# A change to a kernel

A Trainium2 kernel in raw Bass. Each change is traced through the code before it is run; then its result is given, and at the end why.

## The inputs

From the reference program:

~~~python
kernel_name = 'mk_xattn_ffn_d2_seqx_r4_3944a2'
~~~

The reference program's inputs, by name, type and shape:

~~~text
x: float32 [64, 128, 256]
ctx_768: float32 [64, 128, 192]
mask_BxS2_bf1: bool [64, 128]
L0_xattn_Wq: float32 [256, 256]
L0_xattn_Wk: float32 [192, 256]
L0_xattn_Wv: float32 [192, 256]
L0_xattn_Wo: float32 [256, 256]
L0_ffn_w_switch: float32 [256, 8]
L0_ffn_b_switch: float32 [8]
L0_ffn_w1: float32 [8, 256, 1024]
L0_ffn_b1: float32 [8, 1024]
L0_ffn_w2: float32 [8, 1024, 256]
L0_ffn_b2: float32 [8, 256]
L1_xattn_Wq: float32 [256, 256]
L1_xattn_bq: float32 [256]
L1_xattn_Wk: float32 [192, 256]
L1_xattn_bk: float32 [256]
L1_xattn_Wv: float32 [192, 256]
L1_xattn_bv: float32 [256]
L1_xattn_W1: float32 [256, 512]
L1_xattn_b1: float32 [512]
L1_xattn_W2: float32 [512, 256]
L1_xattn_b2: float32 [256]
L1_ffn_ew: float32 [6, 3]
L1_ffn_act_w: float32 [6]
L1_ffn_We: float32 [20, 256, 256]
L1_ffn_be: float32 [20, 256]
L1_ffn_Wq: float32 [6, 256, 256]
L1_ffn_Wk: float32 [6, 256, 256]
L1_ffn_Wv: float32 [6, 256, 256]
L1_ffn_Wo: float32 [6, 256, 256]
L1_ffn_ln_g: float32 [256]
L1_ffn_ln_b: float32 [256]
~~~

## The kernel

This version passes the check below. Parts that the changes do not touch are left out, as marked.

~~~python
from contextlib import ExitStack
import numpy as np
import concourse.bass as bass
from concourse import mybir
F32 = mybir.dt.float32
BF16 = mybir.dt.bfloat16
U8 = mybir.dt.uint8
U32 = mybir.dt.uint32
ALU = mybir.AluOpType
ACT = mybir.ActivationFunctionType
AX = mybir.AxisListType
P = 128
PAIR = 2
# ... lines 14 to 33 left out
NODES, MAX_PREV, CELL_HEADS = 6, 5, 8
KINDS = 5
# ... lines 36 to 41 left out
def fuse_load(eng, io, fused, n, early):
    c, k, edge = fused[n]
    r = n % len(early["late"])
    weT, we = early["late"][r]
    eng.dma_start(weT, half_rows(io["edgesT"][edge])).then_inc(early["late_in"][r], 16)
    eng.dma_start(we, half_rows(io[("L1_ffn_Wq", "L1_ffn_Wk", "L1_ffn_Wv")[k]][c])).then_inc(early["late_in"][r], 16)
def cell_plan():
    plan, at = [], 0
    for c in range(NODES):
        n = min(c + 1, MAX_PREV)
        plan.append(dict(edge=(at + n - 1, at, at + n // 2), src=(c - 1, c - n, c - n + n // 2)))
        at += n
    return plan
def fused_weights(plan):
    return [(c, k, plan[c]["edge"][k]) for c in range(NODES) for k in (TO_Q, TO_K, TO_V)]
def unfold(table, jobs):
# ... lines 58 to 71 stand in the diff
def counted(order, test):
    n, at = 0, {}
    for name, j in order:
        if test(name):
            n += 1
            at[name, j] = n
    return at
FIRST_PE_ORDER = """
K:1 T0.1:3 S1:2 Tx:1 A:3 r.n:6 Q:1 O:3 T1.0:2 T0.0:2 S0:1 V:1 L:5 Tn:4 T1.1:2
"""
FIRST_DVE_ORDER = """
r.oh:5 S0.i0:1 K^:0 S0.i1:1 S1.x0:1 Tx^:0 S1.x1:1 S1.x3:1 S1.i0:1 A^:2 r.n^:5 S1.x2:1 S1.i1:1 Q^:0 S1.i3:1
O^:2 S0.i3:1 S1.i2:1 st1:2 S0.i2:1 S0.x0:0 S0.x1:0 S0.x3:0 V^:0 L^:4 r.sh:4 mk:-1 st:-1 S0.x2:0 Tn^:3
"""
FIRST_ACT_ORDER = """
S1.e1:1 S1.e3:1 S1.e2:1 T1^0:1 T1^1:1 T0^0:1 T0^1:1 S0.e0:0 S0.e1:0 S0.e3:0 r.ex:4 T1^2:1 S0.e2:0 T1^3:1
T0^3:1 T0^2:1 S1.e0:0
"""
# ... lines 90 to 112 stand in the diff
    CAP = int(CAP_FACTOR * B * T / E)
    JOBS = B // PAIR
    W2 = PAIR * T
    X_RING, ROW_RING, GROUP = 4, 6, 4
    MASK_JOBS, SENDS, RING = 4, 3, 3
    plan = cell_plan()
    fused = fused_weights(plan)
    SCALE = 1.0 / np.sqrt(D // CELL_HEADS)
    PAIRS_OF_HEADS = D // 32
    ends = sorted({*range(GROUP - 1, JOBS, GROUP), JOBS - 3, JOBS - 1})
    group_at = {j: k for k, j in enumerate(ends)}
    group_of = [sum(e < j for e in ends) for j in range(JOBS)]
    tiles_of = [(PAIR * (ends[k - 1] + 1 if k else 0), PAIR * (ends[k] + 1)) for k in range(len(ends))]
    def routed(order):
        return [(n, j) for n, j in order if not n.startswith("r.") or j in group_at]
    def masked(order):
# ... lines 129 to 136 stand in the diff
        return n[0] == "S"
    def slots(n):
        return range(2 * int(n[-1]), 2 * int(n[-1]) + 2)
    n_prod = counted(on_pe, lambda n: not is_turn(n) and not is_round(n))
    n_turn = counted([(f"{n[:-2]}^{r}", j) for n, j in on_pe if is_turn(n) for r in slots(n)], lambda n: True)
    n_score = counted([(f"{n}.{r}", j) for n, j in on_pe if is_round(n) for r in range(ROWS)], lambda n: True)
    n_max = counted(on_dve, lambda n: is_round(n) and n[-2] == "x")
    n_inv = counted(on_dve, lambda n: is_round(n) and n[-2] == "i")
    n_used = counted(on_dve, lambda n: n[-1] == "^")
# ... lines 146 to 149 left out
    for n, j in on_pe:
# ... lines 151 to 157 left out
    rounds = [(n, j) for n, j in on_pe if is_round(n)]
    round_before = dict(zip(rounds[1:], rounds))
    def rows(ap, j):
        return ap.rearrange("(g b) t d -> g t b d", b=PAIR)[j]
    with ExitStack() as es:
        def sb(name, shape, dt=F32):
            return es.enter_context(nc.sbuf_tensor("a_" + name, [P] + shape, dt))
        def sem(name):
            return es.enter_context(nc.semaphore("a_" + name))
        wq, wk, wv, wo = (sb(n, [2, D]) for n in ("wq", "wk", "wv", "wo"))
        wsw, bsw = sb("wsw", [2, E]), sb("b_switch", [E])
        xt = sb("x", [X_RING, PAIR, D])
        xn, xT = sb("xn", [PAIR, D]), sb("xT", [2, W2])
        ct = sb("ctxT", [2, 2, W2])
        mku, mkb = sb("mask_u8", [2, MASK_JOBS * W2], U8), sb("mask_add", [2, MASK_JOBS * W2], BF16)
        one_row = sb("one_row", [P], BF16)
# ... lines 174 to 180 stand in the diff
        oT, xn1T = sb("oT", [2, W2]), sb("xn1T", [2, W2])
        xn1 = sb("xn1", [ROW_RING, PAIR, D])
        i8, before = sb("iota_less_E", [E]), sb("tokens_before", [B + 1, E])
        lg = sb("logits", [2 * PAIR * GROUP, E])
        weT, we = sb("edgeT", [RING, 2, D]), sb("edge_w", [RING, 2, D])
        zero = weT[:, 0].rearrange("p c n -> p (c n)")
        ew, aw, be, row5, fw, fb = (cell[n] for n in ("ew", "aw", "be", "row5", "w", "b"))
        e, pb, oh, at = (sb(n, [PAIR * GROUP, E]) for n in ("exp", "gate_probs", "one_hot", "place"))
        mx, pm = sb("mx", [PAIR * GROUP]), sb("pm", [B])
        route, pos, kept = (sb(n, [PAIR * GROUP]) for n in ("route", "pos", "kept"))
        S = [es.enter_context(nc.psum_tensor(f"a_scores{r}", [P, 4, T], F32)) for r in range(ROWS)]
        M = [es.enter_context(nc.psum_tensor(f"a_product{r}", [P, 4, T], F32)) for r in range(BANKS)]
        wq_in, wk_in, wv_in, wo_in, wsw_in, bsw_in = (sem(f"{n}_in") for n in ("wq", "wk", "wv", "wo", "wsw", "b_switch"))
        m_in = [sem(f"mask_in{p}") for p in range(2)]
        v_zeroed, ones_made, mask_made = sem("v_zeroed"), sem("ones_made"), sem("mask_made")
        small_in = sem("small_in")
        job_in = [sem(f"fuse_in{r}") for r in range(RING)]
        w1_in = sem("expert_w1_in")
        x_in, x1_out = ([sem(f"{n}{p}") for p in range(X_RING)] for n in ("x_in", "x1_out"))
        c_in, xn1_out = ([sem(f"{n}{p}") for p in range(2)] for n in ("ctx_in", "xn1_out"))
        sent = [sem(f"sent{p}") for p in range(SENDS)]
        prod, prod_used = sem("product_made"), sem("product_used")
        sco, max_made, exp_made, inv_made, norm_made = \
            sem("scores_made"), sem("max_made"), sem("exp_made"), sem("inv_made"), sem("norm_made")
        turned, pT_made = sem("turned_made"), sem("pT_made")
        xn_made, x1_made, xn1_made = sem("xn_made"), sem("x1_made"), sem("xn1_made")
        stat, var_made, veps_made, rstd_made = \
            ([sem(f"{n}{i}") for i in range(2)] for n in ("stats_made", "var_made", "veps_made", "rstd_made"))
        zero_made, buf_zeroed = sem("zero_made"), sem("buf_zeroed")
        step, shifted, exped, hot, slots_made = \
            sem("vector_step"), sem("shifted"), sem("exped"), sem("one_hot"), sem("slots_made")
# ... lines 212 to 215 left out
        block = es.enter_context(nc.Block())
        def halves(a):
            return a.rearrange("(c p) n -> p c n", p=P)
        @block.sync
        def _(sp):
            def fuse_load(n):
                c, k, edge = fused[n]
                sp.dma_start(weT[:, n % RING], halves(io["edgesT"][edge])).then_inc(job_in[n % RING], 16)
                sp.dma_start(we[:, n % RING], halves(io[("L1_ffn_Wq", "L1_ffn_Wk", "L1_ffn_Wv")[k]][c])).then_inc(job_in[n % RING], 16)
            def load(j):
# ... lines 226 to 228 left out
                sp.dma_start(xt[:, j % X_RING], rows(x, j)).then_inc(x_in[j % X_RING], 16)
                if j >= 2:
                    sp.wait_ge(prod, max(n_prod["K", j - 2], n_prod["V", j - 2]))
                sp.dma_start(ct[:, j % 2], halves(ctx[j])).then_inc(c_in[j % 2], 16)
            def store(j):
                sp.wait_ge(x1_made, j + 1)
                sp.dma_start(rows(scratch["x1"], j), xt[:, j % X_RING]).then_inc(x1_out[j % X_RING], 16)
# ... lines 236 to 238 left out
                sp.dma_start(rows(scratch["xn1"], j), xn1[:, j % ROW_RING]).then_inc(xn1_out[j % 2], 16)
# ... lines 240 to 243 left out
            sp.dma_start(wv[:], halves(io["L0_xattn_Wv_rows"])).then_inc(wv_in, 16)
            sp.dma_start(wo[:], halves(io["L0_xattn_Wo"])).then_inc(wo_in, 16)
            load(1)
            sp.wait_ge(zero_made, 1)
            parts = buf.rearrange("(n p r) d -> n p (r d)", p=P, r=512 // D)
# ... lines 249 to 251 left out
            for j in range(2, JOBS):
                load(j)
                if j % MASK_JOBS == 0 and j + MASK_JOBS < JOBS:
# ... lines 255 to 259 left out
                    sp.dma_start(aw[:], io["L1_ffn_act_w"].partition_broadcast(P)).then_inc(small_in, 16)
                    sp.dma_start(be[:], io["be_cols"]).then_inc(small_in, 16)
                    sp.dma_start(row5[:], io["L1_ffn_be"][plan[-1]["edge"][0]].partition_broadcast(P)).then_inc(small_in, 16)
                if j == 12:
                    sp.wait_ge(buf_zeroed, 16 * parts.shape[0])
# ... lines 265 to 271 stand in the diff
                store(j)
            for n in range(RING, FUSED_FIRST):
# ... lines 274 to 279 stand in the diff
            for p in range(2):
                sp.wait_ge(xn1_out[p], 16 * (JOBS // 2))
        @block.gpsimd
        def _(pool):
            def rsqrt(i, j):
                pool.wait_ge(var_made[i], j + 1)
                nc.gpsimd.tensor_tensor(veps[:, i, j % 2], mv[:, i, j % 2, :, 1], cst[:, C_EPS5:C_EPS5 + 2], ALU.add).then_inc(veps_made[i], 1)
                pool.wait_ge(veps_made[i], j + 1)
                nc.gpsimd.tensor_tensor(rstd[:, i, j % 2], veps[:, i, j % 2], cst[:, C_HALF:C_HALF + 2], ALU.pow).then_inc(rstd_made[i], 1)
            def normal(src, dst, i, j, made):
                pool.wait_ge(rstd_made[i], j + 1)
                for b in range(PAIR):
                    k = nc.gpsimd.tensor_scalar(dst[:, b], src[:, b], mv[:, i, j % 2, b, 0:1], rstd[:, i, j % 2, b:b + 1],
                                                ALU.subtract, ALU.mult)
                k.then_inc(made, 1)
            last_slot = pool.to_reg(E * CAP - 1)
            nc.gpsimd.memset(zero, 0.0).then_inc(zero_made, 1)
            nc.gpsimd.memset(va[:], 0.0).then_inc(v_zeroed, 1)
            pool.wait_ge(consts_in, 16)
            for n, j in on_pool:
                if is_round(n):
# ... lines 301 to 303 left out
                    nc.gpsimd.tensor_tensor(p, p, rinv[:, j % 2, b, r].unsqueeze(2).broadcast_to([P, 4, T]),
                                            ALU.mult).then_inc(norm_made, 1)
# ... lines 306 to 313 left out
                elif n == "nm1":
                    if j >= ROW_RING:
                        p = j - ROW_RING
                        pool.wait_ge(xn1_out[p % 2], 16 * (p // 2 + 1))
                        pool.wait_ge(sent[p % SENDS], 16 * PAIR * (p // SENDS + 1))
                    normal(xt[:, j % X_RING], xn1[:, j % ROW_RING], 1, j, xn1_made)
                elif n == "put":
# ... lines 321 to 323 left out
                    if j == 0:
                        pool.wait_ge(buf_zeroed, 16 * (E * CAP * D // (512 * P)))
                    if j >= SENDS:
                        pool.wait_ge(sent[j % SENDS], 16 * PAIR * (j // SENDS))
                    for b in range(PAIR):
                        g = PAIR * j + b
                        nc.gpsimd.indirect_dma_start(
                            out=buf, out_offset=bass.IndirectOffsetOnAxis(ap=keep["slots"][:, g:g + 1], axis=0),
                            in_=xn1[:, j % ROW_RING, b], in_offset=None, bounds_check=last_slot, oob_is_err=False,
# ... lines 333 to 340 stand in the diff
            act.dma_start(wk[:], halves(io["L0_xattn_Wk_rows"])).then_inc(wk_in, 16)
            act.dma_start(wq[:], halves(io["L0_xattn_Wq"])).then_inc(wq_in, 16)
            act.dma_start(mku[:, 0], mask[0:2 * MASK_JOBS].rearrange("b t -> (b t)").partition_broadcast(P)).then_inc(m_in[0], 16)
            act.dma_start(wsw[:], halves(io["L0_ffn_w_switch"])).then_inc(wsw_in, 16)
            act.dma_start(bsw[:], io["L0_ffn_b_switch"].partition_broadcast(P)).then_inc(bsw_in, 16)
            act.wait_ge(consts_in, 16)
# ... lines 347 to 364 left out
        def _(dve):
            V = nc.vector
            t_step = Tally()
            def product(n, j):
                dve.wait_ge(prod, n_prod[n[:-1], j])
                return bank(n, j)[:].rearrange("p a t -> p (a t)").rearrange("p (u w) -> p u w", w=W2)
# ... lines 371 to 380 left out
            def chain(i):
                i.then_inc(step, 1)
                dve.wait_ge(step, t_step.up())
            for r in range(ROWS):
                V.memset(one_row[32 * r:32 * r + 32], 0.0)
            dve.wait_ge(consts_in, 16)
            chain(V.memset(before[:, 0], 0.0))
# ... lines 388 to 390 left out
            chain(V.tensor_scalar(i8[:], cst[:, C_IOTA:C_IOTA + E], float(E), None, ALU.subtract))
            dve.wait_ge(v_zeroed, 1)
            for n, j in on_dve:
                s, o = j % X_RING, j % 2
                if is_round(n):
# ... lines 396 to 399 left out
                    else:
                        dve.wait_ge(exp_made, n_exp[f"S{b}.e{r}", j])
                        V.reciprocal(rinv[:, o, b, r], rsum[:, o, b, r]).then_inc(inv_made, 1)
                elif n == "mk":
                    g = j // MASK_JOBS
                    dve.wait_ge(m_in[g % 2], 16 * (g // 2 + 1))
                    V.tensor_scalar(mkb[:, g % 2], mku[:, g % 2], 1.0, NEG, ALU.subtract, ALU.mult).then_inc(mask_made, 1)
# ... lines 407 to 409 left out
                elif n == "Tx^":
                    V.tensor_copy(xT[:], product(n, j)).then_inc(prod_used, 1)
                elif n == "Q^":
                    V.tensor_scalar(qT[:, o], product(n, j), 0.25, None, ALU.mult).then_inc(prod_used, 1)
                elif n == "K^":
                    m = product(n, j)
                    V.tensor_scalar(kE[:, o], m, cst[:, C_EVEN:C_EVEN + 1], None, ALU.mult)
                    V.tensor_scalar(kO[:, o], m, cst[:, C_ODD:C_ODD + 1], None, ALU.mult).then_inc(prod_used, 1)
# ... lines 418 to 422 left out
                elif n == "A^":
                    V.tensor_copy(oT[:], product(n, j)).then_inc(prod_used, 1)
                elif n == "O^":
# ... lines 426 to 428 left out
                elif n == "st1":
                    dve.wait_ge(x1_made, j + 1)
                    statistics(xt[:, s], 1, j)
                elif n == "Tn^":
                    V.tensor_copy(xn1T[:], product(n, j)).then_inc(prod_used, 1)
                elif n[0] == "F":
# ... lines 435 to 437 left out
                    V.tensor_scalar(fw[:, c, k], m, ew[:, c, k:k + 1], SCALE if k == TO_Q else 1.0,
                                    ALU.mult, ALU.mult).then_inc(prod_used, 1)
                elif n[0] == "B":
                    c, k, edge = fused[int(n[1:-1])]
                    V.tensor_scalar(fb[:, c, k], product(n, j)[:, 0, 0:2], ew[:, c, k:k + 1], SCALE if k == TO_Q else 1.0,
                                    ALU.mult, ALU.mult).then_inc(prod_used, 1)
                elif n == "L^":
                    dve.wait_ge(bsw_in, 16)
# ... lines 446 to 451 stand in the diff
                    w = t1 - t0
                    def over_e(a):
                        return a[:, 0:w].unsqueeze(2).broadcast_to([P, w, E])
                    def over_t(a):
                        return a.unsqueeze(1).broadcast_to([P, w, E])
                    if n == "r.sh":
                        dve.wait_ge(prod_used, n_used["L^", j])
                        l0 = t0 % (2 * PAIR * GROUP)
                        chain(V.tensor_reduce(mx[:, 0:w], lg[:, l0:l0 + w], AX.X, ALU.max))
                        V.tensor_tensor(pb[:, 0:w], lg[:, l0:l0 + w], over_e(mx), ALU.subtract).then_inc(shifted, 1)
                    elif n == "r.oh":
                        dve.wait_ge(exped, g + 1)
                        chain(V.tensor_reduce(mx[:, 0:w], e[:, 0:w], AX.X, ALU.add))
                        chain(V.reciprocal(mx[:, 0:w], mx[:, 0:w]))
                        chain(V.tensor_tensor(pb[:, 0:w], e[:, 0:w], over_e(mx), ALU.mult))
                        chain(V.tensor_reduce(pm[:, t0:t1], pb[:, 0:w], AX.X, ALU.max))
                        chain(V.tensor_tensor(oh[:, 0:w], pb[:, 0:w], over_e(pm[:, t0:t1]), ALU.is_equal))
                        chain(V.tensor_tensor(at[:, 0:w], oh[:, 0:w], over_t(i8[:]), ALU.mult))
                        chain(V.tensor_reduce(route[:, 0:w], at[:, 0:w], AX.X, ALU.min))
                        chain(V.tensor_tensor(oh[:, 0:w], over_t(i8[:]), over_e(route), ALU.is_equal))
                        for t in range(w):
                            k = V.tensor_tensor(before[:, t0 + t + 1], before[:, t0 + t], oh[:, t], ALU.add)
                            if t < w - 1:
                                chain(k)
                        k.then_inc(hot, 1)
                    else:
                        m = product(n, j).rearrange("p u w -> p (u w)")
                        V.tensor_tensor(at[:, 0:w], m[:, 0:w * E].rearrange("p (t e) -> p t e", e=E), oh[:, 0:w],
                                        ALU.mult).then_inc(prod_used, 1)
                        dve.wait_ge(prod_used, n_used[n, j])
                        chain(V.tensor_reduce(pos[:, 0:w], at[:, 0:w], AX.X, ALU.add))
                        V.tensor_scalar(kept[:, 0:w], pos[:, 0:w], float(CAP), OUT_OF_BOUNDS, ALU.is_gt, ALU.mult)
                        chain(V.tensor_scalar(route[:, 0:w], route[:, 0:w], float(CAP), float(E * CAP - 1), ALU.mult, ALU.add))
                        chain(V.tensor_tensor(pos[:, 0:w], pos[:, 0:w], route[:, 0:w], ALU.add))
# ... lines 486 to 494 stand in the diff
            T_ = nc.tensor
            pe.wait_ge(consts_in, 16)
            pe.wait_ge(ones_made, 1)
            def landed(n, j):
                pe.wait_ge(prod_used, n_used[n + "^", j])
# ... lines 500 to 509 left out
            def product(n, j):
                return free_bank(n + "^", j)[:].rearrange("p a t -> p (a t)").rearrange("p (u w) -> p u w", w=W2)
            def turn_rows(m, src):
                for b in range(PAIR):
                    for u in range(2):
                        i = T_.transpose(m[:, u, b * T:(b + 1) * T], src[:, b, u * P:(u + 1) * P], ident)
# ... lines 516 to 521 left out
            def project_rows(m, w, src):
                for b in range(PAIR):
                    for k in range(2):
                        i = T_.matmul(m[:, b, 0:w.shape[2]], src[:, k, b * T:(b + 1) * T], w[:, k], start=k == 0, stop=k == 1)
                return i
            for n, j in on_pe:
                o = j % 2
                if is_round(n):
                    b = int(n[1])
                    pe.wait_ge(mask_made, j // MASK_JOBS + 1)
                    for r in range(ROWS):
# ... lines 533 to 536 left out
                        off = (PAIR * (j % MASK_JOBS) + b) * T
                        T_.matmul(S[r][:], one_row[g],
                                  mkb[g, j // MASK_JOBS % 2, off:off + T].unsqueeze(1).broadcast_to([32, 4, T]),
# ... lines 540 to 542 left out
                    for k in range(4):
                        u, w = k // 2, (kE, kO)[k % 2]
                        for r in range(ROWS):
                            g = slice(32 * r, 32 * r + 32)
                            i = T_.matmul(S[r][:, k], qT[g, o, u, b * T:(b + 1) * T], w[g, o, u, b * T:(b + 1) * T],
# ... lines 548 to 558 left out
                elif n == "A":
                    m = product(n, j)
                    landed("V", j)
                    for b in range(PAIR):
                        for k in range(4):
                            u = k // 2
                            for r in range(ROWS):
                                pe.wait_ge(pT_made, n_pT[f"T{b}^{r}", j]) if k == 0 else None
                                v = va[:, o, b, 4 * u + r, 2 * (k % 2):2 * (k % 2) + 2].rearrange("t i f -> t (i f)")
                                i = T_.matmul(m[32 * r:32 * r + 32, u, b * T:(b + 1) * T], v, pT[:, b, r, k],
# ... lines 569 to 573 left out
                elif n == "Tn":
                    pe.wait_ge(xn1_made, j + 1)
                    turn_rows(product(n, j), xn1[:, j % ROW_RING]).then_inc(prod, 1)
                elif n == "Q":
                    landed("Tx", j)
                    pe.wait_ge(wq_in, 16)
                    project(product(n, j), wq, xT).then_inc(prod, 1)
# ... lines 581 to 588 left out
                elif n == "O":
                    landed("A", j)
                    pe.wait_ge(wo_in, 16)
                    project_rows(product(n, j), wo, oT).then_inc(prod, 1)
                elif n == "L":
                    landed("Tn", j)
                    pe.wait_ge(wsw_in, 16)
                    project_rows(product(n, j), wsw, xn1T).then_inc(prod, 1)
                elif n == "r.n":
# ... lines 598 to 601 left out
                    T_.matmul(m, cst[:, C_TRI:C_TRI + P], oh[:, 0:t1 - t0], start=True, stop=False)
                    T_.matmul(m, cst[:, C_ONE:C_ONE + P], before[:, t0:t1], start=False, stop=True).then_inc(prod, 1)
# ... lines 604 to 608 left out
                elif n[0] == "B":
                    c, k, edge = fused[int(n[1:])]
                    m = product(n, j)[:, 0]
                    pe.wait_ge(small_in, 64)
                    for o in range(2):
                        for h in range(2):
                            i = T_.matmul(m[:, o:o + 1], we[:, int(n[1:]) % RING, h, o * P:(o + 1) * P], be[:, h, edge:edge + 1],
                                          start=h == 0, stop=h == 1)
# ... lines 617 to 623 stand in the diff
    NR = CAP // P
    HC = H // P
    YB = NR // 2
    HBANKS = 4
    plan = cell_plan()
    fused = fused_weights(plan)
    with ExitStack() as es:
        def sb(name, shape, dt=F32):
# ... lines 632 to 647 stand in the diff
        out, y_made = sem("out"), sem("y_made")
        y_out = [sem(f"y_out{i}") for i in range(YB)]
        block = es.enter_context(nc.Block())
        def tiles(a):
            return a.rearrange("(c p) n -> p c n", p=P)
# ... lines 653 to 659 stand in the diff
            sp.dma_start(b2t[:], io["L0_ffn_b2"].rearrange("e n -> (e n)").partition_broadcast(P)
                         .rearrange("p (e n) -> p e n", e=E)).then_inc(b2_in, 16)
            for e in range(1, E):
# ... lines 663 to 669 stand in the diff
                if e >= 2:
                    sp.wait_ge(out, YB * (e - 1))
                sp.dma_start(w2t[:, s], tiles(w2[e])).then_inc(w2_in[s], 16)
                if e <= NODES:
                    sp.dma_start(cell["w"][:, e - 1, EDGE], tiles(io["L1_ffn_We"][plan[e - 1]["edge"][0]])).then_inc(plain_in[e - 1], 16)
                    sp.dma_start(cell["w"][:, e - 1, OUT], tiles(io["L1_ffn_Wo"][e - 1])).then_inc(plain_in[e - 1], 16)
                if e == 4:
                    for n, a in (("wk", "L1_xattn_Wk_rows"), ("wq", "L1_xattn_Wq"), ("wv", "L1_xattn_Wv_rows"),
                                 ("w1", "L1_xattn_W1"), ("w2", "L1_xattn_W2")):
                        sp.dma_start(early[n][:], tiles(io[a])).then_inc(early[n + "_in"], 16)
                if e == 5:
                    for n in ("bq", "bk", "bv", "b1"):
                        sp.dma_start(early[n][:], io[f"L1_xattn_{n}_cols"]).then_inc(early["column_biases_in"], 16)
                    for n, a in (("b2", "L1_xattn_b2"), ("ln_g", "L1_ffn_ln_g"), ("ln_b", "L1_ffn_ln_b")):
                        sp.dma_start(early[n][:], io[a].partition_broadcast(P)).then_inc(early["row_biases_in"], 16)
                if e == 6:
                    for n in range(FUSED_FIRST, FUSED_FIRST + len(early["late"])):
                        fuse_load(sp, io, fused, n, early)
                if e == E - 1:
                    sp.dma_start(early["routed"][:], rows_of(scratch["xn1"], 0)).then_inc(early["rows0_in"], 16)
                    sp.dma_start(early["x"][:, 0], rows_of(scratch["x1"], 0)).then_inc(early["x0_in"], 16)
                    sp.dma_start(early["ctxT"][:], tiles(io["ctx_pairsT"][0])).then_inc(early["ctx0_in"], 16)
        @block.gpsimd
        def _(pool):
            for c in range(NODES):
                pool.wait_ge(plain_in[c], 32)
                q = cell["ew"][:, c, TO_Q:TO_Q + 1]
                for a, s in ((cell["w"][:, c, EDGE], q), (cell["w"][:, c, OUT], cell["aw"][:, c:c + 1])):
                    nc.gpsimd.tensor_scalar(a, a, s, None, ALU.mult)
                nc.gpsimd.tensor_scalar(cell["b"][:, c, EDGE], cell["be"][:, :, plan[c]["edge"][0]], q, None, ALU.mult)
            nc.gpsimd.tensor_scalar(cell["row5"][:], cell["row5"][:], q, None, ALU.mult)
        @block.tensor
        def _(pe):
            def turn(e):
                pe.wait_ge(rows_in[e % 2], 16 * (e // 2 + 1))
                for u in range(2):
# ... lines 706 to 712 stand in the diff
            for e in range(E):
                s = e % 2
                if e >= 1:
                    pe.wait_ge(w1_in[s], 16 * ((e + 1) // 2 if s else e // 2))
                pe.wait_ge(xT_made, 2 * e + 2)
                for c in range(HC):
# ... lines 719 to 721 left out
                    for u in range(2):
                        i = nc.tensor.matmul(b[:], w1t[s][:, u, c * P:(c + 1) * P], xT[:, s, u], start=u == 0, stop=u == 1)
# ... lines 724 to 726 left out
                pe.wait_ge(w2_in[s], 16 * (e // 2 + 1))
# ... lines 728 to 738 left out
        def _(act):
            dst = scratch["y"].rearrange("(e q n p) d -> e q p n d", e=E, q=YB, n=2)
# ... lines 741 to 751 left out
        def _(dve):
            def rows_turned(e):
                for u in range(2):
                    dve.wait_ge(turned, 2 * e + u + 1)
                    nc.vector.tensor_copy(xT[:, e % 2, u], TB[u][:]).then_inc(xT_made, 1)
            rows_turned(0)
            dve.wait_ge(b2_in, 16)
            for e in range(E):
                if e + 1 < E:
                    rows_turned(e + 1)
                for q in range(YB):
# ... lines 763 to 765 left out
                    nc.vector.tensor_tensor(y[:, q], Y[q][:], b2t[:, e].unsqueeze(1).broadcast_to([P, 2, D]),
# ... lines 767 to 769 left out
O4:2 f.Ab1:0 Q5:2 f.W1a:0 f.W1b:0 f.Tx:-1 f.W2:0 T2.0:1 S5:2 T2.1:1 V2:1 f.Q:-1 f.Txn:0 V5:2 Q0:0 K0:0 A2:1
# ... lines 771 to 782 left out
Q5^:2 f.W1a^:0 f.W1b^:0 f.Tx^:-1 S2.i3:1 f.W2^:0 f.st3:0 S5.x1:2 f.nm3:0 S5.x2:2 S5.x0:2
# ... lines 784 to 801 left out
f.W1b:0 f.W2:0 B14:0 f.Q:1 F16:0 f.Txn:0 Q0:0 K0:0 S0:0 K1:0 f.K:1 V0:0 T0.0:0 f.Sb0:1 T0.1:0 f.V:1 A0:0 O0:0
f.Tb0.0:1 Q1:0 B15:0 S1:0 K2:0 V1:0 K3:0 f.Tb0.1:1 f.Sb1:1 T1.0:0 T1.1:0 F17:0 A1:0 f.Ab0:1 O1:0 f.Tb1.0:1
f.Tb1.1:1 Q2:0 f.Ab1:1 S2:0 f.W1a:1 f.W1b:1 f.Tx:2 f.W2:1 V2:0 B16:0 T2.0:0 f.K:2 f.Txn:1 K0:1 Q0:1 T2.1:0
# ... lines 805 to 824 left out
F14^:0 B13^:0 B12^:0 f.Sb1.i3:0 f.Ab0^:0 f.x:1 F15^:0 f.Ab1^:0 f.W1a^:0 f.Tx^:1 f.W1b^:0 f.W2^:0 f.st3:0
# ... lines 826 to 830 left out
S2.i1:0 S2.i2:0 f.W2^:1 f.st3:1 B16^:0 f.nm3:1 f.Txn^:1 f.K^:2 S2.i3:0 K0^:1 Q0^:1 S0.x1:1 A2^:0 S0.x3:1
# ... lines 832 to 837 left out
S2.i0:1 f.Tx^:3 S2.i3:1 f.W2^:2 f.st3:2 S5.x0:0 f.nm3:2 S5.x2:0 S5.x3:0 f.Txn^:2 f.Q^:3 S5.x1:0 Q0^:2 S5.i2:0
# ... lines 839 to 853 left out
def phase_second_layer(nc, io, scratch, keep, cell, cst, early, out):
    ctx = io["ctx_pairsT"]
    B, T, D = io["x"].shape
    JOBS = B // PAIR
    W2 = PAIR * T
# ... lines 859 to 862 left out
    on_pe, on_dve, on_act, on_pool = (headed(head, unfold(order, JOBS)) for head, order in (
        (PE_HEAD, PE_ORDER), (DVE_HEAD, DVE_ORDER), (ACT_HEAD, ACT_ORDER), (POOL_HEAD, POOL_ORDER)))
    fused = fused_weights(plan)
    SCALE = 1.0 / np.sqrt(D // CELL_HEADS)
    def is_turn(n):
        return n.startswith("T") or n.startswith("f.Tb")
# ... lines 869 to 872 left out
    n_prod = counted(on_pe, lambda n: not is_turn(n) and not is_round(n))
    n_turn = counted([(f"{n[:-2]}^{r}", j) for n, j in on_pe if is_turn(n) for r in slots(n)], lambda n: True)
    n_score = counted([(f"{n}.{r}", j) for n, j in on_pe if is_round(n) for r in range(ROWS)], lambda n: True)
    n_max = counted(on_dve, lambda n: n[-2] == "x" and is_round(n))
    n_inv = counted(on_dve, lambda n: n[-2] == "i" and is_round(n))
    n_used = counted(on_dve, lambda n: n[-1] == "^")
# ... lines 879 to 883 left out
    for n, j in on_pe:
# ... lines 885 to 891 left out
    rounds = [(n, j) for n, j in on_pe if is_round(n)]
    round_before = dict(zip(rounds[1:], rounds))
    with ExitStack() as es:
        def sb(name, shape, dt=F32):
            return es.enter_context(nc.sbuf_tensor("c_" + name, [P] + shape, dt))
        def sem(name):
            return es.enter_context(nc.semaphore("c_" + name))
        wq, wk, wv, w1, w2 = (early[n] for n in ("wq", "wk", "wv", "w1", "w2"))
        bq, bk, bv, b1, b2, ln_g, ln_b = (early[n] for n in ("bq", "bk", "bv", "b1", "b2", "ln_g", "ln_b"))
# ... lines 901 to 907 stand in the diff
        mv, veps, rstd = sb("mean_var", [3, PAIR, 2]), sb("var_eps", [3, PAIR]), sb("rstd", [3, PAIR])
        nd = sb("nodes", [JOBS_IN_FLIGHT, 4, 2, W2])
        qT, kT, oT = (sb(n, [2, 2, W2]) for n in ("qT", "kT", "oT"))
        va = sb("v", [2, PAIR, D])
        pTF = sb("front_probsT", [ROWS, 4, T])
        hid = prF[:, 0:2].rearrange("p a j t -> p (a j t)").rearrange("p (h w) -> p h w", w=W2)
        nmax, rsum, rinv = (sb(n, [FRONT_NODES + NODES, ROWS, 4]) for n in ("neg_max", "row_sum", "row_inv"))
        fw, fb, row5, ew, be = (cell[n] for n in ("w", "b", "row5", "ew", "be"))
        late, late_in = early["late"], early["late_in"]
        S = [es.enter_context(nc.psum_tensor(f"c_scores{r}", [P, 4, T], F32)) for r in range(ROWS)]
        M = [es.enter_context(nc.psum_tensor(f"c_product{r}", [P, 4, T], F32)) for r in range(BANKS)]
        wq_in, wk_in, wv_in, w1_in, w2_in, bias_in, row_in = \
            (early[f"{n}_in"] for n in ("wq", "wk", "wv", "w1", "w2", "column_biases", "row_biases"))
        zeroed = sem("v_zeroed")
        x_in = [sem(f"x_in{p}") for p in range(JOBS_IN_FLIGHT)]
        c_in, r_in, gathered, stored = ([sem(f"{n}{p}") for p in range(2)] for n in ("ctx_in", "routed_in", "gathered", "stored"))
        prod, prod_used = sem("product_made"), sem("product_used")
        sco, max_made, exp_made, inv_made, norm_made = \
            sem("scores_made"), sem("max_made"), sem("exp_made"), sem("inv_made"), sem("norm_made")
        turned, pT_made, v_made = sem("turned_made"), sem("pT_made"), sem("v_made")
        x2_made, front_made, b2_made, x3_done = sem("x2_made"), sem("front_made"), sem("b2_added"), sem("x3_made")
        xn_made, x3b_made, x5_made, x5n_made, scaled, fin_made = \
            sem("xn_made"), sem("x3_ln_b_made"), sem("x5_made"), sem("x5_normed"), sem("fin_scaled"), sem("fin_made")
        stat = [sem(f"stats_made{i}") for i in range(3)]
        var_made = [sem(f"var_made{i}") for i in range(3)]
        veps_made = [sem(f"veps_made{i}") for i in range(3)]
        rstd_made = [sem(f"rstd_made{i}") for i in range(3)]
# ... lines 935 to 946 left out
        def loaded(eng, pair, first, j):
            eng.wait_ge(*((first, 16) if j == 0 else (pair[j % len(pair)], 16 * ((j - 1) // len(pair) + 1))))
        block = es.enter_context(nc.Block())
        @block.sync
        def _(sp):
# ... lines 952 to 954 left out
            def load_rows(j):
                sp.wait_ge(prod, n_prod["f.Tx", j - 1])
                sp.dma_start(xg[:], rows_of(scratch["xn1"], j)).then_inc(r_in[j % 2], 16)
                if j >= JOBS_IN_FLIGHT:
                    sp.wait_ge(x3_done, j - JOBS_IN_FLIGHT + 1)
                sp.dma_start(x2[:, j % JOBS_IN_FLIGHT], rows_of(scratch["x1"], j)).then_inc(x_in[j % JOBS_IN_FLIGHT], 16)
# ... lines 961 to 963 left out
            def next_fuse_load(n):
                sp.wait_ge(prod, n_prod[f"B{n - len(late)}", 0])
                fuse_load(sp, io, fused, n, early)
# ... lines 967 to 972 left out
            for j in range(2, JOBS):
# ... lines 974 to 977 left out
            for j in range(JOBS - STORES_BEHIND, JOBS):
                store(j)
            for p in range(2):
                sp.wait_ge(stored[p], 16 * (JOBS // 2))
        @block.gpsimd
        def _(pool):
            def wide(a):
                return a.unsqueeze(1).broadcast_to([P, PAIR, D])
            def rsqrt(i, j, eps):
                pool.wait_ge(var_made[i], j + 1)
                nc.gpsimd.tensor_tensor(veps[:, i], mv[:, i, :, 1], cst[:, eps:eps + 2], ALU.add).then_inc(veps_made[i], 1)
                pool.wait_ge(veps_made[i], j + 1)
                nc.gpsimd.tensor_tensor(rstd[:, i], veps[:, i], cst[:, C_HALF:C_HALF + 2], ALU.pow).then_inc(rstd_made[i], 1)
            last_slot = pool.to_reg(scratch["y"].shape[0] - 1)
            for n, j in on_pool:
                s = j % JOBS_IN_FLIGHT
                if is_round(n):
                    pool.wait_ge(inv_made, n_inv[n[:-2] + "i" + n[-1], j])
                    r, i, e = int(n[-1]), index_of(n), probs(n)[:, int(n[-1])]
                    nc.gpsimd.tensor_tensor(e, e, rinv[:, i, r].unsqueeze(2).broadcast_to([P, 4, T]),
                                            ALU.mult).then_inc(norm_made, 1)
# ... lines 999 to 1021 left out
                elif n == "e.f1":
# ... lines 1023 to 1025 left out
                    nc.gpsimd.tensor_tensor(fin[:], x5[:], wide(ln_g[:]), ALU.mult).then_inc(scaled, 1)
# ... lines 1027 to 1050 left out
        def _(dve):
# ... lines 1052 to 1075 left out
            for n, j in on_dve:
                s = j % JOBS_IN_FLIGHT
                if is_round(n):
# ... lines 1079 to 1082 left out
                    else:
                        dve.wait_ge(exp_made, n_exp[n[:-2] + "e" + n[-1], j])
                        V.reciprocal(rinv[:, i, r], rsum[:, i, r]).then_inc(inv_made, 1)
# ... lines 1086 to 1090 left out
                        k = V.scalar_tensor_tensor(out=x2[:, s, b], in0=xg[:, b], scalar=keep["gate"][:, g:g + 1],
                                                   in1=x2[:, s, b], op0=ALU.mult, op1=ALU.add)
# ... lines 1093 to 1098 left out
                elif n == "f.Tx^":
                    if j == 0:
                        dve.wait_ge(bias_in, 16 * 4)
                    V.tensor_copy(xT[:], product(n, j)).then_inc(prod_used, 1)
# ... lines 1103 to 1153 left out
                elif n[0] == "F":
                    c, k, edge = fused[int(n[1:-1])]
                    V.tensor_scalar(fw[:, c, k], product(n, j), ew[:, c, k:k + 1], SCALE if k == TO_Q else 1.0,
                                    ALU.mult, ALU.mult).then_inc(prod_used, 1)
                elif n[0] == "B":
                    c, k, edge = fused[int(n[1:-1])]
                    V.tensor_scalar(fb[:, c, k], product(n, j)[:, 0, 0:2], ew[:, c, k:k + 1], SCALE if k == TO_Q else 1.0,
                                    ALU.mult, ALU.mult).then_inc(prod_used, 1)
# ... lines 1162 to 1172 left out
        def _(pe):
# ... lines 1174 to 1224 left out
            for n, j in on_pe:
# ... lines 1226 to 1271 left out
                elif n[0] == "A":
# ... lines 1273 to 1275 left out
                    for k in range(4):
                        b, u = k % 2, k // 2
                        for r in range(ROWS):
                            pe.wait_ge(pT_made, n_pT[f"T{c}^{r}", j]) if k == 0 else None
                            h = 32 * (4 * u + r)
                            i = T_.matmul(m[32 * r:32 * r + 32, u, b * T:(b + 1) * T], va[:, group(c), b, h:h + 32],
# ... lines 1282 to 1289 left out
                elif n == "f.K":
                    loaded(pe, c_in, early["ctx0_in"], j)
                    project(product(n, j), (wk, ct)).then_inc(prod, 1)
                elif n == "f.V":
                    loaded(pe, c_in, early["ctx0_in"], j)
                    project_rows(product(n, j), (wv, ct)).then_inc(prod, 1)
                elif n == "f.Q":
                    landed("f.Tx", j)
                    project(product(n, j), (wq, xT)).then_inc(prod, 1)
                elif n in ("f.W1a", "f.W1b"):
# ... lines 1300 to 1302 left out
                    project(product(n, j), (w1[:, :, h:h + 2 * P], oF)).then_inc(prod, 1)
                elif n == "f.W2":
# ... lines 1305 to 1310 left out
                elif n[0] == "B":
# ... lines 1312 to 1322 left out
                elif n[0] == "O":
                    c = node_of(n)
                    node_landed(c - 1, j)
                    project(product(n, j), (fw[:, c, EDGE], node(s, c - 1)), (fw[:, c, OUT], oT[:, group(c)]),
                            between=lambda: landed(f"A{c}", j)).then_inc(prod, 1)
# ... lines 1328 to 1339 left out
def build(nc, io, out):
    B, T, D = io["x"].shape
    E = io["L0_ffn_w_switch"].shape[1]
    CAP = int(CAP_FACTOR * B * T / E)
    scratch = {n: nc.dram_tensor(n, s, F32, kind="Internal").ap() for n, s in (
        ("x1", (B, T, D)), ("xn1", (B, T, D)), ("buf", (E * CAP, D)), ("y", (E * CAP, D)))}
    with ExitStack() as es:
        def sb(name, shape, dt=F32):
            return es.enter_context(nc.sbuf_tensor(name, [P] + shape, dt))
        cst = sb("consts_sb", [C_END])
        keep = {"gate": sb("gates", [B]), "slots": sb("slots", [B], U32)}
        consts_in = es.enter_context(nc.semaphore("consts_in"))
        cell = {"w": sb("cell_w", [NODES, KINDS, 2, D]), "b": sb("cell_b", [NODES, KINDS - 1, 2]),
# ... lines 1353 to 1362 stand in the diff
                     ("probs", [2, ROWS, 4, T]), ("probsT", [2, ROWS, 4, T])):
            early[n] = sb("c_" + n, s)
        for n in ("wq", "wk", "wv", "w1", "w2", "column_biases", "row_biases", "rows0", "x0", "ctx0"):
            early[n + "_in"] = es.enter_context(nc.semaphore(f"c_{n}_in"))
        early["late"] = [(t[:, 1, 2 * h].rearrange("p j t -> p (j t)").rearrange("p (c n) -> p c n", n=D),
# ... lines 1368 to 1374 stand in the diff
          "L1_xattn_Wq", "L1_xattn_Wk", "L1_xattn_Wv", "L1_xattn_W1", "L1_xattn_W2", "L1_xattn_b2",
          "L1_ffn_ew", "L1_ffn_act_w", "L1_ffn_We", "L1_ffn_be", "L1_ffn_Wq", "L1_ffn_Wk", "L1_ffn_Wv",
          "L1_ffn_Wo", "L1_ffn_ln_g", "L1_ffn_ln_b"]
def whole_tiles(a, axis):
    pad = [(0, -a.shape[i] % P if i == axis else 0) for i in range(a.ndim)]
    return np.ascontiguousarray(np.pad(a, pad))
def lay_out(inputs):
# ... lines 1382 to 1390 left out
    for n in ("bq", "bk", "bv", "b1"):
        arrays[f"L1_xattn_{n}_cols"] = np.ascontiguousarray(np.asarray(inputs[f"L1_xattn_{n}"]).reshape(-1, P).T)
# ... lines 1393 to 1397 left out
def kernel(**inputs):
# ... lines 1399 to 1402 left out
    io = {n[3:]: nc.dram_tensor(n, a.shape, mybir.dt.from_np(a.dtype), kind="ExternalInput").ap()
# ... lines 1404 to 1407 left out
~~~

## The check

Each version is built for the chip and then run in the instruction-level simulator with its race detector on. The run must end, and the outputs must be finite and agree with the reference within bounds. A version can fail by a data race, a semaphore race, a deadlock, NaN or inf, wrong values, a read of memory that it has not written, or a refusal by the build. The simulator fills memory that was never written with NaN and refuses most reads of bytes that still belong to an earlier tile. The race detector takes semaphore waits and drains, with what follows from them, as order. Queue order serves between TensorE's matmuls and transposes, except in the row-tile case below; on another engine it does not order a compute instruction's write after an earlier compute instruction's read, whatever the distance. It also counts as data races, when nothing orders them, two engines on one PSUM bank and 32-partition quadrant, reads included; two matmuls from different row tiles of one tiling mode into one bank and quadrant; and two Pool instructions in which different Q7 cores both read or both write the same 16 partitions, the cores being counted from each operand's start partition. A wait on an engine's compute instruction covers its earlier compute instructions. Most reads of SBUF or PSUM bytes last written under another tensor's name are refused, padding included.

## Change 1, to the kernel above

~~~diff
--- before.py
+++ after.py
@@ -58,14 +58,9 @@
     order = [(t.rpartition(":")[0], int(t.rpartition(":")[2])) for t in table.split()]
     first, last = min(s for _, s in order), max(s for _, s in order)
     return [(name, k - s) for k in range(min(first, 0), jobs + last) for name, s in order if 0 <= k - s < jobs]
-def with_fused(order, table, job_of, at):
-    order = list(order)
-    for line in table.strip().splitlines():
-        behind, *pieces = line.split()
-        name, k = behind.split(":")
-        i = 0 if name == "start" else order.index((name, job_of(int(k)))) + 1
-        order[i:i] = [(p, at) for p in pieces]
-    return order
+def ended(table, order, jobs):
+    tail = [(t.rpartition(":")[0], jobs - int(t.rpartition(":")[2])) for t in table.split()]
+    return [x for x in order if x not in tail] + tail
 def headed(table, order):
     head = [(t.rpartition(":")[0], int(t.rpartition(":")[2])) for t in table.split()]
     return head + [x for x in order if x not in head]
@@ -90,23 +85,16 @@
 FIRST_POOL_ORDER = """
 rs:1 nm:1 rs1:4 S0.n0:2 nm1:4 S0.n1:2 S1.n0:2 S1.n1:2 S1.n3:2 S1.n2:2 S0.n3:2 S0.n2:2 put:9
 """
-FUSE_PE_PLACES = """
-Tn:1 F0
-L:1 B0
-Tn:0 F1
-L:0 B1 F2 F3
-r.n:0 B2 B3 F4 F5 B4 B5
+FIRST_PE_TAIL = """
+A:1 O:1 L:3 Tn:2 F0:1 Tn:1 r.n:3 L:2 B0:1 L:1 F1:1 B1:1 r.n:1 F2:1 B2:1 F3:1 B3:1 F4:1 B4:1 F5:1 B5:1
 """
-FUSE_DVE_PLACES = """
-Tn^:1 F0^
-L^:1 B0^
-Tn^:0 F1^
-r.oh:0 B1^ F2^ F3^
-r.n^:0 B2^ B3^ F4^ F5^ B4^ B5^
+FIRST_DVE_TAIL = """
+A^:1 O^:1 st1:1 L^:3 r.sh:3 Tn^:2 F0^:1 r.oh:3 Tn^:1 r.n^:3 L^:2 B0^:1 L^:1 r.sh:1 r.oh:1 F1^:1 B1^:1 r.n^:1
+gate:1 F2^:1 B2^:1 F3^:1 B3^:1 F4^:1 B4^:1 F5^:1 B5^:1
 """
 CAP_FACTOR = 0.5
 OUT_OF_BOUNDS = 65536.0
-def phase_first_layer(nc, io, scratch, keep, cst, consts_in, cell, w1_first):
+def phase_first_layer(nc, io, scratch, keep, cst, consts_in, cell, first):
     x, ctx, mask, buf = io["x"], io["ctx_pairsT"], io["mask_BxS2_bf1"], scratch["buf"]
     B, T, D = x.shape
     E = io["L0_ffn_w_switch"].shape[1]
@@ -129,8 +117,7 @@
         return [(n, j) for n, j in order if (n != "mk" or j % MASK_JOBS == 0)]
     on_pe, on_dve, on_act, on_pool = (masked(routed(unfold(t, JOBS))) for t in
                                       (FIRST_PE_ORDER, FIRST_DVE_ORDER, FIRST_ACT_ORDER, FIRST_POOL_ORDER))
-    on_pe = with_fused(on_pe, FUSE_PE_PLACES, lambda back: JOBS - 1 - back, JOBS - 1)
-    on_dve = with_fused(on_dve, FUSE_DVE_PLACES, lambda back: JOBS - 1 - back, JOBS - 1)
+    on_pe, on_dve = ended(FIRST_PE_TAIL, on_pe, JOBS), ended(FIRST_DVE_TAIL, on_dve, JOBS)
     def is_turn(n):
         return n[0] == "T" and n[1] in "01"
     def is_round(n):
@@ -174,7 +161,7 @@
         stats, mv = sb("stats", [2, PAIR, 6]), sb("mean_var", [2, 2, PAIR, 2])
         veps, rstd = sb("var_eps", [2, 2, PAIR]), sb("rstd", [2, 2, PAIR])
         qT = sb("qT", [2, 2, W2])
-        kE, kO = sb("kT_even", [2, 2, W2]), sb("kT_odd", [2, 2, W2])
+        kE, kO = first["kT_even"], sb("kT_odd", [2, 2, W2])
         va = sb("v_even_odd", [2, PAIR, PAIRS_OF_HEADS, 4, 16])
         pr, pT = sb("probs", [2, PAIR, ROWS, 4, T]), sb("probsT", [PAIR, ROWS, 4, T])
         nmax, rsum, rinv = (sb(n, [2, PAIR, ROWS, 4]) for n in ("neg_max", "row_sum", "row_inv"))
@@ -265,7 +252,7 @@
                     for n in range(RING):
                         fuse_load(n)
                 if j == 16:
-                    sp.dma_start(w1_first[:], halves(io["L0_ffn_w1"][0])).then_inc(w1_in, 16)
+                    sp.dma_start(first["w1"], halves(io["L0_ffn_w1"][0])).then_inc(w1_in, 16)
                 if j >= X_RING - 1:
                     store(j - X_RING + 1)
             for j in range(JOBS - X_RING + 1, JOBS - 1):
@@ -274,6 +261,9 @@
                 sp.wait_ge(prod, n_prod[f"B{n - RING}", JOBS - 1])
                 fuse_load(n)
             store(JOBS - 1)
+            for p in range(SENDS):
+                sp.wait_ge(sent[p], 16 * PAIR * len(range(p, JOBS, SENDS)))
+            sp.dma_start(first["rows"], halves(buf[0:CAP])).then_inc(first["rows_in"], 16)
             sp.wait_ge(w1_in, 16)
             for p in range(X_RING):
                 sp.wait_ge(x1_out[p], 16 * (JOBS // X_RING))
@@ -333,8 +323,6 @@
                         ).then_inc(sent[j % SENDS], 16)
                 else:
                     raise ValueError(n)
-            for p in range(SENDS):
-                pool.wait_ge(sent[p], 16 * PAIR * len(range(p, JOBS, SENDS)))
         @block.scalar
         def _(act):
             act.dma_start(cst[:], io["consts"]).then_inc(consts_in, 16)
@@ -446,6 +434,10 @@
                     l0 = PAIR * j % (2 * PAIR * GROUP)
                     V.tensor_tensor(lg[:, l0:l0 + PAIR], product(n, j)[:, :, 0:E],
                                     bsw[:].unsqueeze(1).broadcast_to([P, PAIR, E]), ALU.add).then_inc(prod_used, 1)
+                elif n == "gate":
+                    gate = keep["gate"][:, 0:B]
+                    chain(V.reciprocal(gate, pm[:]))
+                    V.tensor_tensor(gate, gate, pm[:], ALU.mult)
                 elif n[0:2] == "r.":
                     g = group_at[j]
                     t0, t1 = tiles_of[g]
@@ -486,9 +478,6 @@
                         V.tensor_tensor(keep["slots"][:, t0:t1], pos[:, 0:w], kept[:, 0:w], ALU.add).then_inc(slots_made, 1)
                 else:
                     raise ValueError(n)
-            gate = keep["gate"][:, 0:B]
-            chain(V.reciprocal(gate, pm[:]))
-            V.tensor_tensor(gate, gate, pm[:], ALU.mult)
         @block.tensor
         def _(pe):
             ident = cst[:, C_ID:C_ID + P]
@@ -617,7 +606,7 @@
                     i.then_inc(prod, 1)
                 else:
                     raise ValueError(n)
-def phase_experts(nc, io, scratch, cst, cell, w1_first, early):
+def phase_experts(nc, io, scratch, cst, cell, first, early):
     w1, w2 = io["L0_ffn_w1"], io["L0_ffn_w2"]
     E, D, H = w1.shape
     CAP = scratch["buf"].shape[0] // E
@@ -632,16 +621,17 @@
             return es.enter_context(nc.sbuf_tensor("e_" + name, [P] + shape, dt))
         def sem(name):
             return es.enter_context(nc.semaphore("e_" + name))
-        w1t = [w1_first, sb("w1", [2, H])]
+        w1t = [first["w1"], sb("w1", [2, H])]
         w2t = sb("w2", [2, HC, D])
         b1t, b2t = sb("b1", [E, HC]), sb("b2", [E, D])
-        xr, xT = sb("rows", [2, NR, D]), sb("rowsT", [2, 2, CAP])
+        xr, xT = [first["rows"], sb("rows", [NR, D])], sb("rowsT", [2, 2, CAP])
         hT = sb("hidden", [HC, CAP])
         y = sb("y", [YB, 2, D])
         TB = [es.enter_context(nc.psum_tensor(f"e_turned{r}", [P, CAP], F32)) for r in range(2)]
         HB = [es.enter_context(nc.psum_tensor(f"e_hidden{r}", [P, CAP], F32)) for r in range(HBANKS)]
         Y = [es.enter_context(nc.psum_tensor(f"e_out{r}", [P, 2, D], F32)) for r in range(YB)]
-        rows_in, w1_in, w2_in = ([sem(f"{n}{s}") for s in range(2)] for n in ("rows_in", "w1_in", "w2_in"))
+        w1_in, w2_in = ([sem(f"{n}{s}") for s in range(2)] for n in ("w1_in", "w2_in"))
+        rows_in = [first["rows_in"], sem("rows_in1")]
         b1_in, b2_in = sem("b1_in"), sem("b2_in")
         plain_in = [sem(f"plain_in{c}") for c in range(NODES)]
         turned, xT_made, hid, hid_made = sem("turned"), sem("xT_made"), sem("hidden"), sem("hidden_made")
@@ -653,7 +643,6 @@
         @block.sync
         def _(sp):
             buf = scratch["buf"].rearrange("(e r) d -> e r d", e=E)
-            sp.dma_start(xr[:, 0], tiles(buf[0])).then_inc(rows_in[0], 16)
             sp.dma_start(b1t[:], io["b1_cols"].rearrange("e p c -> p e c")).then_inc(b1_in, 16)
             sp.wait_ge(rows_in[0], 16)
             sp.dma_start(w2t[:, 0], tiles(w2[0])).then_inc(w2_in[0], 16)
@@ -663,7 +652,7 @@
                 s = e % 2
                 if e >= 2:
                     sp.wait_ge(turned, 2 * (e - 1))
-                sp.dma_start(xr[:, s], tiles(buf[e])).then_inc(rows_in[s], 16)
+                sp.dma_start(xr[s][:], tiles(buf[e])).then_inc(rows_in[s], 16)
                 if e >= 2:
                     sp.wait_ge(hid, HC * (e - 1))
                 sp.dma_start(w1t[s][:], tiles(w1[e])).then_inc(w1_in[s], 16)
@@ -706,7 +695,7 @@
                     if e >= 1:
                         pe.wait_ge(xT_made, 2 * e - 1 + u)
                     for n in range(NR):
-                        i = nc.tensor.transpose(TB[u][:, n * P:(n + 1) * P], xr[:, e % 2, n, u * P:(u + 1) * P],
+                        i = nc.tensor.transpose(TB[u][:, n * P:(n + 1) * P], xr[e % 2][:, n, u * P:(u + 1) * P],
                                                 cst[:, C_ID:C_ID + P])
                     i.then_inc(turned, 1)
             turn(0)
@@ -901,7 +890,8 @@
         xg, x2, ct, pr, pT, prF = (early[n] for n in ("routed", "x", "ctxT", "probs", "probsT", "front_probs"))
         x3 = sb("x3", [JOBS_IN_FLIGHT, PAIR, D])
         xn, x5, fin = sb("xn", [PAIR, D]), sb("x5", [PAIR, D]), sb("fin", [PAIR, D])
-        xT, qF, kE, kO = (sb(n, [2, W2]) for n in ("xT", "front_qT", "front_kT_even", "front_kT_odd"))
+        xT, qF = sb("xT", [2, W2]), sb("front_qT", [2, W2])
+        kE, kO = early["front_keys"][:, 0], early["front_keys"][:, 1]
         oF = sb("front_oT", [2, W2])
         vE, vO = sb("v_even", [PAIR, D]), sb("v_odd", [PAIR, D])
         stats = sb("stats", [3, PAIR, 6])
@@ -1353,10 +1343,13 @@
                 "row5": sb("last_edge_b", [D]), "ew": sb("ew", [NODES, 3]), "aw": sb("act_w", [NODES]),
                 "be": sb("be", [2, io["L1_ffn_We"].shape[0]])}
         front_probs = sb("c_front_probs", [ROWS, 4, T])
-        w1_first = front_probs[:].rearrange("p r j t -> p (r j t)").rearrange("p (c n) -> p c n", c=2)
-        phase_first_layer(nc, io, scratch, keep, cst, consts_in, cell, w1_first)
+        keys = sb("front_keys", [2, 2, PAIR * T])
+        first = {"w1": front_probs[:].rearrange("p r j t -> p (r j t)").rearrange("p (c n) -> p c n", c=2),
+                 "kT_even": keys, "rows": keys[:].rearrange("p o u w -> p (o u) w"),
+                 "rows_in": es.enter_context(nc.semaphore("e_rows_in0"))}
+        phase_first_layer(nc, io, scratch, keep, cst, consts_in, cell, first)
         W2, HID = PAIR * T, io["L1_xattn_W1"].shape[1] // P
-        early = {"front_probs": front_probs}
+        early = {"front_probs": front_probs, "front_keys": keys}
         for n, s in (("wq", [2, D]), ("wk", [2, D]), ("wv", [2, D]), ("w1", [2, HID * P]), ("w2", [HID, D]),
                      ("bq", [2]), ("bk", [2]), ("bv", [2]), ("b1", [HID]), ("b2", [D]), ("ln_g", [D]), ("ln_b", [D]),
                      ("routed", [PAIR, D]), ("x", [JOBS_IN_FLIGHT, PAIR, D]), ("ctxT", [2, W2]),
@@ -1368,7 +1361,7 @@
                           t[:, 1, 2 * h + 1].rearrange("p j t -> p (j t)").rearrange("p (c n) -> p c n", n=D))
                          for t in (early["probs"], early["probsT"]) for h in range(2)]
         early["late_in"] = [es.enter_context(nc.semaphore(f"c_fuse_in{r}")) for r in range(len(early["late"]))]
-        phase_experts(nc, io, scratch, cst, cell, w1_first, early)
+        phase_experts(nc, io, scratch, cst, cell, first, early)
         phase_second_layer(nc, io, scratch, keep, cell, cst, early, out)
 _PLAIN = ["x", "ctx_768", "L0_xattn_Wq", "L0_xattn_Wk", "L0_xattn_Wv", "L0_xattn_Wo", "L0_ffn_w_switch",
           "L0_ffn_b_switch", "L0_ffn_w1", "L0_ffn_w2", "L0_ffn_b2",
~~~

### Trace

1. Hunks in order, facts only.
   - `with_fused` goes and `ended(table, order, jobs)` comes: tail entries become `(name, jobs - s)`, are taken out of the order and appended.
   - `FUSE_*_PLACES` go; `FIRST_PE_TAIL` and `FIRST_DVE_TAIL` come. They touch products A, O, L, Tn, r.n, F, B, the buffers `xn1T`, `oT`, `lg`, `oh`, and semaphores `prod`, `prod_used`, `hot`, `shifted`.
   - The parameter becomes `first`; `on_pe` and `on_dve` use `ended`.
   - `kE` of layer one becomes `first["kT_even"]`.
   - The w1 load names `first["w1"]`.
   - SP waits on `sent`, then loads `first["rows"]` from `buf[0:CAP]`, incrementing `rows_in`; Pool's final `sent` waits go.
   - The gate computation moves into the DVE order as "gate".
   - Experts: `xr` becomes a list, `w1t` and `rows_in` take their first element from `first`, the first load of rows goes, and indexing becomes `xr[s]`.
   - Second layer: `kE`, `kO` become halves of `front_keys`.
   - `build`: allocates `front_keys`, semaphore `e_rows_in0` and the dictionary `first`.

2. Shapes. `TB` is `[P, CAP]` F32 in one bank and YB is `NR // 2`; with T=128 and D=256 the key tensor is [P,2,2,256], 4 KiB per partition. The rows view is [P,4,256], and `halves(buf[0:CAP])` with CAP=512 is also [128,4,256]. With E=8, B is 64 and JOBS is 32; these numbers are used below. Space: layer one swaps 4 KiB for 4 KiB, experts drop half of an 8 KiB `rows`, and layer two drops `front_kT_even` and `front_kT_odd` of 2 KiB each. There is no growth.

3. Does the early rows DMA overwrite `kE` while scores still read it? SP first runs `store(JOBS - 1)`, with `sp.wait_ge(x1_made, j + 1)`. Job 31's x1 follows PE's O31, which follows every S round in PE order. `sp.wait_ge(prod, n_prod[f"B{n - RING}", JOBS - 1])` puts SP behind PE's B2, later than all reads of `kE`, and the K^ writes precede those scores. This closes.

4. Does that DMA read `buf` before the scatter lands? SP waits `sent[p]` for `16 * PAIR * len(range(p, JOBS, SENDS))`: 11, 11 and 10 puts times 32. These are the full counts, which the Trainium skill's DMA page requires for landed data. The waits removed from Pool are replaced by these on SP, and they also cover DMA reads of `xn1` and the slots. This closes.

5. Is `rows_in[0]` counted right? The first 16 come from layer one, the next from e=2, issued after `sp.wait_ge(turned, 2)`, and turn(0) first waits 16. `turn` waits `16 * (e // 2 + 1)`. The writer and reader both go through the tensor `front_keys`. The semaphore lives in `build`'s stack. This closes.

6. Layer two's `kE` is an AP [P,2,W2], the same shape as before. Its bytes are rewritten by DVE in that phase under the same name. The lines that write it are left out; nothing in the printed part changes its shape.

7. The gate: `pm` is last written in r.oh31 by a chained op, and "gate" follows r.n^31. `chain(V.reciprocal(gate, pm[:]))` waits before the multiply. The name "gate" ends neither in "^" nor starts with "S", so the printed counts ignore it. This closes.

8. Product order in the tails. PE: A31 O31 L29 Tn30 F0 Tn31 r.n29 L30 B0 L31 F1 B1 r.n31 F2 B2 and so on. DVE consumption: A^31 O^31 L^29 Tn^30 F0^ Tn^31 r.n^29 L^30 B0^ L^31 F1^ B1^ r.n^31 F2^ B2^ and so on. The sequences match, so no bank cycle arises. Groups end at 27, 29, 31, so r.n:3 and r.n:1 name real entries, and r.n27 stays in the main part.

9. Could the tail deadlock? Tn31 needs `xn1_made` 32, so nm1 of job 31, which needs st1 31 (placed before in the DVE tail) and, for p=25, `xn1_out` and put 25. Put 25 stands at Pool step 34 and nm1 31 at step 35; its slots come from r.n^27 in the main part. SP has issued the stores up to 30 before it waits on B0. r.n29 needs r.oh29, which needs r.ex29 on ACT at step 33, after T^31 at step 32. No cycle is seen.

10. Router buffers: r.oh31 writes `oh` after r.n^29 on DVE, which waited for `prod` of r.n29, so PE has finished reading. `pb` and `mx` are rewritten by r.sh31 after the chained r.oh29. `lg` for groups 29 and 31 uses columns 8 to 11 and 12 to 15. This closes.

11. Now `xn1T`. It is `sb("xn1T", [2, W2])`, one buffer for one job. Writer: `V.tensor_copy(xn1T[:], product(n, j))` in Tn^. Reader: `project_rows(product(n, j), wsw, xn1T)` in L, after `landed("Tn", j)`. In the old table PE has `L:5 ... Tn:4`: at step 35 L30 comes first, then Tn31. Since DVE's Tn^31 waits for `prod` of Tn31, which covers the earlier L30, the overwrite was ordered after the read.

12. In the new tail Tn31 stands before L30: `Tn:2 F0:1 Tn:1 r.n:3 L:2`. DVE's Tn^31 waits only for `n_prod["Tn", 31]`, which does not include L30. Is anything else holding it? Before Tn^31 DVE has L^29, r.sh29, Tn^30, F0^ and r.oh29; none waits for L30. L^30 comes after Tn^31. So the write of `xn1T` is not held behind L30's read.

13. Is the opposite order forced, with L30 after Tn^31? L30 waits for `n_used["Tn^", 30]`, an earlier count. r.n29 ahead of it on PE waits for `hot`, set by r.oh29, which precedes Tn^31. `free_bank`'s lines are left out. Four score tensors leave at most four banks for products; with four in rotation, L30 reuses the bank of Tn30, four products back (Tn30, F0, Tn31, r.n29), consumed before Tn^31. Nothing printed orders the pair. Both are released close together: after r.oh29, DVE goes to Tn^31 and PE to r.n29 and then L30.

14. If some hidden wait did place L30 after Tn^31, job 30's logits would be those of job 31, giving wrong routes. Either way the job-30 product is unsound. L31 itself reads the right contents. `oT` has no such swap: A31 and O31 keep their order with A^31 between. F and B use the weight ring: F3's load waits for B0, which follows F0 on PE, and this closes.

15. Weighing: the key sharing and the early rows load hold. The fault is the tail placing Tn31 ahead of L30 with a single `xn1T`: DVE's write and TensorE's read of the same SBUF bytes are unordered. The forecast is a data race reported there, with wrong values as the lesser possibility if a left-out bank wait orders the two.

Verdict before the run: it fails with a data race (chance of passing: 4 in 100).

### Result

The version failed with a data race.

~~~text
RaceCondition: Single-core race (core 0)
READ(a_xn1T) without proper synchronization with prior op WRITE(a_xn1T) which is DVE instruction #1287, but this READ is only synchronized with DVE instructions through #1286.
Prior Instruction I-5976 : DVE TensorCopy wait:S[a_product_made]>=262 out=[dt.float32@a_xn1T_set:[[512, 128], [1, 512]]] in=[dt.float32@a_product1_set:[[512, 128], [1, 512]]]  update:S[a_product_used]++1
Current Instruction I-12198 :  PE Matmult wait:S[a_product_used]>=260 out=[dt.float32@a_product3_set:[[512, 128], [1, 8]]] in=[dt.float32@a_wsw_set:[[16, 128], [1, 8]], dt.float32@a_xn1T_set:[[512, 128], [1, 128]]] start_tensor_calc=True stop_tensor_calc=False tile_size=(128, 128) tile_position=(0, 0) 
~~~

## Trying a fix

Steps 11 to 13 found it. DVE instruction #1287, a wait at 262, is Tn^31 writing `a_xn1T`; the PE Matmult waiting at 260 is L30, reading behind Tn^30 only. Tn31 must follow L30 in `FIRST_PE_TAIL`, with `FIRST_DVE_TAIL` in step.

~~~diff
--- before.py
+++ after.py
@@ -87,8 +87,8 @@
 """
 FIRST_PE_TAIL = """
-A:1 O:1 L:3 Tn:2 F0:1 Tn:1 r.n:3 L:2 B0:1 L:1 F1:1 B1:1 r.n:1 F2:1 B2:1 F3:1 B3:1 F4:1 B4:1 F5:1 B5:1
+A:1 O:1 L:3 Tn:2 F0:1 r.n:3 L:2 Tn:1 B0:1 L:1 F1:1 B1:1 r.n:1 F2:1 B2:1 F3:1 B3:1 F4:1 B4:1 F5:1 B5:1
 """
 FIRST_DVE_TAIL = """
-A^:1 O^:1 st1:1 L^:3 r.sh:3 Tn^:2 F0^:1 r.oh:3 Tn^:1 r.n^:3 L^:2 B0^:1 L^:1 r.sh:1 r.oh:1 F1^:1 B1^:1 r.n^:1
+A^:1 O^:1 st1:1 L^:3 r.sh:3 Tn^:2 F0^:1 r.oh:3 r.n^:3 L^:2 Tn^:1 B0^:1 L^:1 r.sh:1 r.oh:1 F1^:1 B1^:1 r.n^:1
 gate:1 F2^:1 B2^:1 F3^:1 B3^:1 F4^:1 B4^:1 F5^:1 B5^:1
 """
~~~

Tn^31 waits for `prod` of Tn31, which now covers L30, so the overwrite follows the read; L30 still follows Tn^30 through `landed`. Tn30 has L29 before it already. Both engines keep one product order, and the counts are computed from the tables. r.n29 needs only r.oh29, so no wait cycle appears. No space is added. The remaining risk is a second fault in the shared keys or the early rows load, hidden until now. Chance of passing: 88 in 100.

The patched version passed the check.

The pass confirms that Tn31 behind L30 closes the race; the patched version was not run on a chip. The patch cures the fault. It gives up turning job 31 ahead of r.n29 and L30; a second `xn1T` buffer would be another place to mend. "reading behind Tn^30 only" is false: the message has that read synchronized through #1286. "r.n29 needs only r.oh29" omits its bank wait, a likely one in left-out lines.

## Why change 1 failed

The deciding rule is the checker's: a wait on an engine's compute instruction covers that engine's earlier compute instructions, and no later ones. The kernel before the change had `L:5` ahead of `Tn:4`, so each Tn's `prod` increment also covered the L that last read the single `xn1T`. The Trainium skill's overview says that the engines run in parallel and synchronize only through semaphores, so a chip could use job 31's rows for job 30's logits.

The trace in hindsight. The forecast of a data race was right. Step 12 decided it, with step 13 excluding the reverse order. The message bears out the 32 jobs assumed in step 2 and the four-bank rotation supposed in step 13. Steps 9 and 13 rested on left-out lines for the waits of r.ex and r.n, and step 6 on the unprinted writer of the second layer's keys. The patched version's pass settles, for the simulator, the open doubts about the key sharing and the early rows load, and shows no deadlock in the reordered tail. The wrong logits of step 14 would come from the same fault; the failing run reports the race and not its values.

To carry over. When a static issue order is rewritten by hand, check for every single-buffered intermediate that its last reader still precedes, on its own engine, the product whose completion releases the next overwrite, or that another wait holds the overwrite behind that reader. Matching product order between the two engines does not show this.
